# A change to a kernel

A Trainium2 kernel in raw Bass. Each change is traced through the code before it is run; then its result is given, and at the end why.

## The kernel

This version passes the check below. Parts that the changes do not touch are left out, as marked.

~~~python
from contextlib import ExitStack, contextmanager
import concourse.bass as bass
import numpy as np
from concourse import mybir
P = 128
B, T, D = 8, 256, 256
TILES = B * T // P
KT = D // P
E, FF = 8, 256
LN_EPS = 1e-5
F32 = mybir.dt.float32
BF16 = mybir.dt.bfloat16
# ... lines 13 to 21 left out
    def sem(name):
        taken.append(nc.alloc_semaphore(name=name))
        return taken[-1]
    c["sem"] = sem
# ... lines 26 to 28 left out
def constants(nc, c, sb, sem):
    c["ident"] = sb("ident", [P, P], F32)
# ... lines 31 to 34 left out
    ident, ones, mhalf, zrow = c["ident"], c["ones"], c["mhalf"], c["zrow"]
    with nc.Block() as block:
        @block.gpsimd
        def _(pool):
            pool.memset(ident[:, :], 0.0).then_inc(const_set, 1)
# ... lines 40 to 43 left out
            pool.affine_select(out=ident[:, :], in_=ident[:, :], compare_op=ALU.not_equal, fill=1.0, base=0,
# ... lines 45 to 60 left out
def layer_norm(nc, name, c, x_sb, xnT, extra=None, ssq=None, w_scale=None):
    n_ex = extra[0].shape[2] if extra else 0
    with ExitStack() as ctx:
        sb = lambda n, s, d=F32: ctx.enter_context(nc.sbuf_tensor(f"{name}_{n}", s, d))
        ps = lambda n, s, d=F32: ctx.enter_context(nc.psum_tensor(f"{name}_{n}", s, d))
        sem = lambda n: c["sem"](f"{name}_{n}")
# ... lines 67 to 87 left out
        with nc.Block() as block:
# ... lines 89 to 124 left out
            def _(pool):
                pool.wait_ge(mean_var_done, TILES)
                pool.tensor_scalar(vare[:, :], mv[:, :, 1], LN_EPS, None, ALU.add).then_inc(vare_done, 1)
# ... lines 128 to 130 left out
            def _(pe):
# ... lines 132 to 135 left out
                with pe.Fori(0, TILES // 2) as i:
                    for s in range(2):
                        pe.wait_ge(xn_done, 2 * i + s + 1)
                        pe.wait_ge(xT_copied, 4 * i)
                        for k in range(KT):
                            mm = pe.transpose(ps_t[s][:, k * P:(k + 1) * P], xn[:, s, k * P:(k + 1) * P],
                                              c["ident"][:, :])
# ... lines 143 to 152 left out
            def _(act):
                with act.Fori(0, TILES // 2) as i:
                    for s in range(2):
# ... lines 156 to 158 left out
                        act.copy(xT[:, s, :], ps_t[s][:, :]).then_inc(xT_copied, 1)
                        act.copy(xnT[:, :, bass.ds((2 * i + s) * P, P)],
                                 ps_t[s][:, :].rearrange("p (k t) -> p k t", k=KT)).then_inc(xT_copied, 1)
def router(nc, name, c, logits, wc, ssq=None, expert_scale=None):
    with ExitStack() as ctx:
        sb = lambda n, s, d=F32: ctx.enter_context(nc.sbuf_tensor(f"{name}_{n}", s, d))
        sem = lambda n: c["sem"](f"{name}_{n}")
# ... lines 166 to 171 left out
        before = sb("before", [P, E, E])
# ... lines 173 to 179 left out
        with nc.Block() as block:
# ... lines 181 to 185 left out
            def _(pool):
# ... lines 187 to 190 left out
                if ssq is not None:
                    pool.tensor_scalar(rs[:, :], ssq[:, :], 1e-6, None, ALU.add).then_inc(mask_set, 1)
# ... lines 193 to 199 left out
            def _(dve):
# ... lines 201 to 212 left out
                after(dve.tensor_reduce(mx[:, :], lg[:, :, :], AX.X, ALU.max))
# ... lines 214 to 224 left out
                after(dve.tensor_reduce(rank[:, :, :], ge[:, :, :, :], AX.X, ALU.add))
                after(dve.scalar_tensor_tensor(out=wc[:, :, :], in0=rank[:, :, :], scalar=2.0, in1=pe_[:, :, :],
                                               op0=ALU.is_lt, op1=ALU.mult))
                after(dve.tensor_reduce(den[:, :], wc[:, :, :], AX.X, ALU.add))
# ... lines 229 to 235 left out
def experts(nc, name, c, x_sb, xnT, wc, w_gu, w_dn, func):
    U = 4
    with ExitStack() as ctx:
        sb = lambda n, s, d=F32: ctx.enter_context(nc.sbuf_tensor(f"{name}_{n}", s, d))
        ps = lambda n, s, d=F32: ctx.enter_context(nc.psum_tensor(f"{name}_{n}", s, d))
        sem = lambda n: c["sem"](f"{name}_{n}")
# ... lines 242 to 254 left out
        with nc.Block() as block:
# ... lines 256 to 268 left out
            def _(pe):
                pe.wait_ge(w_loaded, 32 * E)
                with pe.Fori(0, TILES // 2) as i:
                    for s in range(2):
# ... lines 273 to 276 left out
                        with pe.Fori(0, E // U) as j:
# ... lines 278 to 284 left out
                            def turn(u):
                                pe.wait_ge(h_done, n0 + u + 3)
                                pe.wait_ge(hT_done, n0 + u)
                                for k in range(KT):
                                    mm = pe.transpose(ps_h[u % 2][:, k * P:(k + 1) * P], h[:, u % 2, k * P:(k + 1) * P],
                                                      c["ident"][:, :])
# ... lines 291 to 311 left out
            def _(act):
                act.sem_inc(hT_done, 1)
                with act.Fori(0, TILES // 2) as i:
                    for s in range(2):
                        with act.Fori(0, E // U) as j:
# ... lines 317 to 321 left out
                            def copy_hT(u):
                                act.wait_ge(h_turned, n0 + u + 1)
                                act.wait_ge(down_done, n0 + u - 1 if u >= 1 else n0)
                                act.copy(hT[:, u % 2, :], ps_h[u % 2][:, 0:FF]).then_inc(hT_done, 1)
# ... lines 326 to 333 left out
            def _(dve):
                dve.sem_inc(h_done, 2)
                with dve.Fori(0, TILES // 2) as i:
                    for s in range(2):
# ... lines 338 to 347 left out
                        dve.tensor_tensor(x_sb[:, 2 * i + s, :], ps_o[s][:, 0:D], x_sb[:, 2 * i + s, :],
                                          ALU.add).then_inc(x_added, 1)
# ... lines 350 to 367 left out
VH = HV // G
CH = T // P
LEVELS = 7
# ... lines 371 to 373 left out
def gdn_gates(nc, name, c, ba, ins, gates, gc_rows):
    with ExitStack() as ctx:
        sb = lambda n, s, d=F32: ctx.enter_context(nc.sbuf_tensor(f"{name}_{n}", s, d))
        ps = lambda n, s, d=F32: ctx.enter_context(nc.psum_tensor(f"{name}_{n}", s, d))
        sem = lambda n: c["sem"](f"{name}_{n}")
# ... lines 379 to 391 left out
        with nc.Block() as block:
# ... lines 393 to 420 left out
            def _(pe):
# ... lines 422 to 426 left out
                for a in range(4):
                    mm = pe.transpose(ps_r[:, a * P:(a + 1) * P], gc[:, 4 * a:4 * a + 4, :].rearrange("p t h -> p (t h)"),
                                      c["ident"][:, :])
                mm.then_inc(pe_step, 1)
            @block.vector
            def _(dve):
                dve.wait_ge(loaded, 32)
                dve.tensor_tensor(u[:, :, :], ba[:, :, HV:2 * HV], per_head(dtb), ALU.add).then_inc(dve_step, 1)
# ... lines 435 to 440 left out
                dve.tensor_tensor(g[:, :, :], g[:, :, :], au[:, :, :], ALU.add).then_inc(dve_step, 1)
# ... lines 442 to 454 left out
def gdn_main(nc, name, c, x_sb, xnT, ins, gates, gc_rows):
    with ExitStack() as ctx:
        sb = lambda n, s, d=F32: ctx.enter_context(nc.sbuf_tensor(f"{name}_{n}", s, d))
        ps = lambda n, s, d=F32: ctx.enter_context(nc.psum_tensor(f"{name}_{n}", s, d))
        sem = lambda n: c["sem"](f"{name}_{n}")
        beta, gc, eg, beg, kd = (gates[n] for n in ("beta", "gc", "eg", "beg", "kd"))
        ident = c["ident"]
        wq = sb("wq", [P, 2, KT, 3, 512])
        wz, wo = sb("wz", [P, 2, KT, 512]), sb("wo", [P, 2, VH, D])
# ... lines 464 to 466 left out
        neg_mask = sb("neg_mask", [P, LEVELS, 64])
        neg_mask0 = sb("neg_mask0", [P, P])
        eps_t, qk_scale = sb("eps_t", [P, CH, 4]), sb("qk_scale", [P, CH, 4])
        xb = sb("xb", [P, 2, KT, T])
# ... lines 471 to 478 left out
        X, XT = sb("X", [P, CH, VH, P]), sb("XT", [P, CH, VH, P])
        Y = sb("Y", [P, LEVELS - 1, CH, VH, P])
        sq = sb("sq", [P, CH, 512])
        ssq, r = sb("ssq", [P, CH, 4]), sb("r", [P, CH, 4])
        nrm = sb("nrm", [P, CH, 4, P])
        qkT = sb("qkT", [P, CH, 4, P])
        kdk = sb("kdk", [P, VH, P])
        vb = sb("vb", [P, CH, VH, P])
        vn = sb("vn", [P, CH, VH, P])
        S = sb("S", [P, VH, P])
        t1 = sb("t1", [P, VH, P])
        sz = sb("sz", [P, CH, VH, P])
        og = X
        oss, orr = sb("oss", [P, CH, VH]), sb("orr", [P, CH, VH])
        ogT = nrm
        PJ = [ps(f"PJ{k}", [P, 512]) for k in range(2)]
        IY = [ps(f"IY{k}", [P, 512]) for k in range(2)]
        IX = [ps(f"IX{k}", [P, 512]) for k in range(2)]
        GB = [ps(f"GB{k}", [P, 512]) for k in range(2)]
        const_loaded, const_set, w_ready = sem("const_loaded"), sem("const_set"), sem("w_ready")
        wq_loaded, wzo_loaded, wo_scaled = sem("wq_loaded"), sem("wzo_loaded"), sem("wo_scaled")
        gcb_loaded = [sem(f"gcb_loaded{k}") for k in range(2)]
        x_loaded = [sem(f"x_loaded{k}") for k in range(2)]
# ... lines 502 to 515 stand in the diff
        M_done, A_done, X0_step, Y_masked, kdk_done, r1_step, sz_done = (
            sem("M_done"), sem("A_done"), sem("X0_step"), sem("Y_masked"), sem("kdk_done"), sem("r1_step"), sem("sz_done"))
        og_step, oss_done, orr_step, orr_done, ogn_done, x_added, zeroed = (
            sem("og_step"), sem("oss_done"), sem("orr_step"), sem("orr_done"), sem("ogn_done"), sem("x_added"), sem("zeroed"))
        heads4 = lambda t, cc: t[:, cc, :, :].rearrange("p u n -> p (u n)")
        cols = lambda bank: bank[:, :].rearrange("p (u n) -> p u n", u=4)
        def channels(bank, m):
            return bank[:, :].rearrange("p (k h w n) -> p k h w n", k=2, h=2, w=2)[:, m // 2, :, m % 2, :]
        def blocks(t, cc, l, odd):
            return t[:, cc, :, :].rearrange("p u (n w b) -> p u n w b", w=2, b=1 << l)[:, :, :, odd, :]
        def split(bank, l, odd):
            return bank[:, :].rearrange("p (u n w b) -> p u n w b", u=VH, w=2, b=1 << l)[:, :, :, odd, :]
        def packed(bank_half, l):
            return bank_half.rearrange("p (u n b) -> p u n b", u=VH, b=1 << l)
        def run(eng, one):
            with eng.Fori(0, NG) as g:
                with eng.Fori(0, B // 2 - 1) as h:
                    one(g * B + h * 2, g, h * 2, 0, g * (B // 2) + h, g, h * 2 + 1, False)
                    one(g * B + h * 2 + 1, g, h * 2 + 1, 1, g * (B // 2) + h, g, h * 2 + 2, False)
                one(g * B + B - 2, g, B - 2, 0, g * (B // 2) + B // 2 - 1, g, B - 1, False)
                one(g * B + B - 1, g, B - 1, 1, g * (B // 2) + B // 2 - 1, g + 1, 0, True)
        NL = LEVELS - 1
        with nc.Block() as block:
            @block.sync
            def _(sp):
                def load_x(b1, g1, s1):
                    sp.dma_start(xb[:, s1, :, :], xnT[:, :, bass.ds(b1 * T, T)]).then_inc(x_loaded[s1], 16)
                    sp.dma_start(xt[:, s1, :, :], xnT[:, :, bass.ds(b1 * T + (g1 % 2) * P, P)]).then_inc(x_loaded[s1], 16)
                def load_weights(g1):
                    sp.dma_start(wq[:, g1 % 2, :, :, :], ins["gdn_wq"][g1]).then_inc(wq_loaded, 16)
                    sp.dma_start(wz[:, g1 % 2, :, :], ins["gdn_wz"][g1]).then_inc(wzo_loaded, 16)
                    sp.dma_start(wo[:, g1 % 2, :, :], ins["gdn_wo"][g1]).then_inc(wzo_loaded, 16)
# ... lines 548 to 553 left out
                def one(i, g, b, s, pair, gn, bn, last):
# ... lines 555 to 559 left out
                    sp.wait_ge(z_done, i * 2)
# ... lines 561 to 570 left out
                sp.wait_ge(wzo_loaded, 32 * (NG + 1))
                sp.wait_ge(x_loaded[0], 32 * (1 + NG * (B // 2)))
            @block.gpsimd
            def _(pool):
# ... lines 575 to 585 left out
                pool.memset(Y[:, :, :, :, :], 0.0).then_inc(zeroed, 1)
                pool.wait_ge(const_set, 7)
                pool.wait_ge(const_loaded, 64)
                def one(i, g, b, s, pair, gn, bn, last):
# ... lines 590 to 592 left out
                    for cc in range(CH):
                        gci = gc[:, b * 2 + cc, bass.ds(g * VH, VH)].unsqueeze(2)
                        for t, m in ((dl, mask_lo), (du, mask_up)):
# ... lines 596 to 599 left out
                            pool.tensor_tensor(t[:, cc, :, :], t[:, cc, :, :], bcast(m[:, :].unsqueeze(1), [P, VH, P]),
                                               ALU.add).then_inc(decayed, 1)
                    pool.wait_ge(ssq_done, i * 2 + 2)
                    pool.tensor_tensor(ssq[:, :, :], ssq[:, :, :], eps_t[:, :, :], ALU.add).then_inc(r_step, 1)
# ... lines 604 to 614 left out
                    for cc in range(CH):
                        pool.wait_ge(M_done, i * 2 + cc + 1)
                        pool.tensor_tensor(X[:, cc, :, :], dl[:, cc, :, :], bcast(neg_mask0[:, :].unsqueeze(1), [P, VH, P]),
                                           ALU.mult).then_inc(X0_step, 1)
                        pool.wait_ge(X0_step, i * 4 + 2 * cc + 1)
                        pool.tensor_tensor(X[:, cc, :, :], X[:, cc, :, :], bcast(ident[:, :].unsqueeze(1), [P, VH, P]),
                                           ALU.add).then_inc(X0_step, 1)
                    for cc in range(CH):
                        pool.wait_ge(oss_done, i * 2 + cc + 1)
                        pool.tensor_tensor(oss[:, cc, :], oss[:, cc, :], eps_t[:, cc, :], ALU.add).then_inc(orr_step, 1)
# ... lines 625 to 633 left out
            def _(pe):
                def proj(i1, g1, s1, k):
                    if k >= 2:
                        pe.wait_ge(raw_copied, i1 * 4 + k - 1)
                    for kt in range(KT):
                        lhs = xt[:, s1, kt, :] if k < 2 else xb[:, s1, kt, (k - 2) * P:(k - 1) * P]
                        mm = pe.matmul(PJ[k % 2][:, :], lhs, wq[:, g1 % 2, kt, min(k, 2), :],
                                       start=(kt == 0), stop=(kt == KT - 1))
# ... lines 642 to 644 left out
                for k in range(4):
                    proj(0, 0, 0, k)
                pe.wait_ge(const_loaded, 64)
                pe.wait_ge(zeroed, 2)
                def one(i, g, b, s, pair, gn, bn, last):
                    i1, s1 = i + 1, 1 - s
                    def turn_qk(cc):
                        pe.wait_ge(conv_done, i * 4 + 2)
                        pe.wait_ge(vn_copied, i * 2)
                        pe.wait_ge(ogT_copied, i * 2)
                        for m in range(4):
                            mm = pe.transpose(channels(GB[cc], m), qkv[:, s, m, cc * P:(cc + 1) * P], ident[:, :])
                        mm.then_inc(qk_turned, 1)
                    def turn_v(cc):
                        pe.wait_ge(conv_done, i * 4 + 4)
                        pe.wait_ge(x_added, i)
                        for m in range(4):
                            mm = pe.transpose(channels(IX[cc], m), qkv[:, s, 4 + m, cc * P:(cc + 1) * P], ident[:, :])
                        mm.then_inc(v_turned, 1)
                    def turn_back(cc):
                        pe.wait_ge(nrm_done, i * 2 + cc + 1)
# ... lines 666 to 671 stand in the diff
                        pe.wait_ge(wq_loaded, (g + 2) * 16)
                    pe.wait_ge(x_loaded[s1], (pair + 1) * 32 if s1 else (pair + 2) * 32)
                    pe.wait_ge(raw_copied, i * 4 + 4)
                    pe.wait_ge(sz_done, i * 2)
                    proj(i1, gn, s1, 0)
                    turn_v(0)
                    turn_v(1)
                    proj(i1, gn, s1, 1)
                    turn_back(0)
                    turn_back(1)
                    proj(i1, gn, s1, 2)
                    pe.wait_ge(qkT_copied, i * 2 + 2)
                    pe.wait_ge(og_step, i * 3)
                    for n, (bank, m0, done) in enumerate(((IY[0], 2, kk_done), (IY[1], 0, qk_done))):
                        for cc in range(CH):
                            for kh in range(2):
                                mm = pe.matmul(bank[:, (2 * cc + kh) * P:(2 * cc + kh + 1) * P], qkT[:, cc, 2 + kh, :],
                                               qkT[:, cc, m0 + kh, :], start=True, stop=True)
                        mm.then_inc(done, 1)
                    proj(i1, gn, s1, 3)
                    for cc in range(CH):
                        pe.wait_ge(X0_step, i * 4 + 2 * cc + 2)
                        pe.wait_ge(A_done, i * 2 + 2)
                        for u in range(VH):
                            mm = pe.transpose(IY[cc][:, u * P:(u + 1) * P], X[:, cc, u, :], ident[:, :])
# ... lines 697 to 703 stand in the diff
                                               blocks(XT, cc, l, 1)[:, u, :, :], start=True, stop=True)
                            mm.then_inc(y_done, 1)
# ... lines 706 to 736 stand in the diff
                    pe.wait_ge(kdk_done, i + 1)
# ... lines 738 to 744 stand in the diff
                    four(GB[0], lambda u: XT[:, 1, u, :], lambda u: vb[:, 1, u, :]).then_inc(vn_done, 1)
                    pe.wait_ge(vn_copied, i * 2 + 2)
                    four(IY[1], lambda u: du[:, 1, u, :], lambda u: vn[:, 1, u, :]).then_inc(o_done, 1)
                    for cc, bank in enumerate((GB[1], IX[0])):
                        pe.wait_ge(ogn_done, i * 2 + cc + 1)
                        for u in range(VH):
                            mm = pe.transpose(bank[:, u * P:(u + 1) * P], og[:, cc, u, :], ident[:, :])
                        mm.then_inc(og_turned, 1)
                    for cc in range(CH):
                        pe.wait_ge(ogT_copied, i * 2 + cc + 1)
                        pe.wait_ge(og_step, i * 3 + 3)
                        pe.wait_ge(wo_scaled, g + 1)
                        for u in range(VH):
                            mm = pe.matmul(IX[1][:, cc * D:(cc + 1) * D], ogT[:, cc, u, :], wo[:, g % 2, u, :],
                                           start=(u == 0), stop=(u == VH - 1))
                    mm.then_inc(out_done, 1)
                run(pe, one)
            @block.scalar
            def _(act):
                def copy_raw(i1, k):
                    act.wait_ge(proj_done, i1 * 4 + k + 1)
                    act.copy(raw[:, 2 * k:2 * k + 2, TAPS - 1:], PJ[k % 2][:, :].rearrange("p (m t) -> p m t", m=2)
                             ).then_inc(raw_copied, 1)
                def tanh(i1, k):
                    act.wait_ge(conv_step, i1 * 32 + 8 * k + 8)
                    act.wait_ge(conv_done, i1 * 4 + k)
                    act.activation(th[:, :, :], cv[:, 2 * k:2 * k + 2, :], ACT.Tanh).then_inc(tanh_done, 1)
                act.wait_ge(zeroed, 2)
                for k in range(4):
                    copy_raw(0, k)
                for k in range(4):
                    tanh(0, k)
                def one(i, g, b, s, pair, gn, bn, last):
                    i1 = i + 1
                    for cc in range(CH):
                        act.wait_ge(qk_turned, i * 2 + cc + 1)
                        act.activation(sq[:, cc, :], GB[cc][:, :], ACT.Square).then_inc(squared, 1)
                    copy_raw(i1, 0)
                    for n, (t, cc) in enumerate(((dl, 0), (du, 0), (dl, 1), (du, 1))):
                        act.wait_ge(decayed, i * 4 + n + 1)
                        act.activation(heads4(t, cc), heads4(t, cc), ACT.Exp,
                                       scale=(-1.0 if t is dl else 1.0)).then_inc(exped, 1)
                        if n == 0:
                            copy_raw(i1, 1)
                    for cc in range(CH):
                        act.wait_ge(back_turned, i * 2 + cc + 1)
                        act.copy(qkT[:, cc, :, :].rearrange("p m n -> p (m n)"), GB[cc][:, :]).then_inc(qkT_copied, 1)
                    copy_raw(i1, 2)
# ... lines 793 to 814 stand in the diff
                        act.wait_ge(og_step, i * 3 + (1 if cc == 0 else 3))
                        act.activation(sq[:, cc, :], heads4(og, cc), ACT.Square, scale=float(DH) ** -0.5
                                       ).then_inc(og_squared, 1)
                    for cc, bank in enumerate((GB[1], IX[0])):
                        act.wait_ge(og_turned, i * 2 + cc + 1)
                        act.copy(heads4(ogT, cc), bank[:, :]).then_inc(ogT_copied, 1)
                run(act, one)
            @block.vector
            def _(dve):
                def conv_tap(i1, g1, k, j, m):
                    t = 2 * k + m
                    n = 8 * k + 2 * (TAPS - 1 - j) + m
                    w = cw[:, g1, t, j:j + 1]
                    if j == TAPS - 1:
                        if m == 0:
                            dve.wait_ge(raw_copied, i1 * 4 + k + 1)
                        dve.tensor_scalar(cv[:, t, :], raw[:, t, j:j + T], w, None, ALU.mult).then_inc(conv_step, 1)
                    else:
                        dve.wait_ge(conv_step, i1 * 32 + n - 1)
                        dve.scalar_tensor_tensor(out=cv[:, t, :], in0=raw[:, t, j:j + T], scalar=w, in1=cv[:, t, :],
                                                 op0=ALU.mult, op1=ALU.add).then_inc(conv_step, 1)
                def conv_end(i1, k, s1):
                    dve.wait_ge(tanh_done, i1 * 4 + k + 1)
                    dve.scalar_tensor_tensor(out=qkv[:, s1, 2 * k:2 * k + 2, :], in0=th[:, :, :], scalar=1.0,
                                             in1=cv[:, 2 * k:2 * k + 2, :], op0=ALU.add, op1=ALU.mult).then_inc(conv_done, 1)
                def conv_pieces(i1, g1, s1):
                    pieces = []
                    for k in range(4):
                        for j in range(TAPS - 1, -1, -1):
                            for m in range(2):
                                pieces.append((conv_tap, i1, g1, k, j, m))
                        pieces.append((conv_end, i1, k, s1))
                    order = []
                    for k in range(4):
                        taps = pieces[9 * k:9 * k + 8]
                        order += taps[:4] + ([pieces[9 * k - 1]] if k else []) + taps[4:]
                    return order + [pieces[35]]
# ... lines 852 to 856 left out
                def one(i, g, b, s, pair, gn, bn, last):
                    i1, s1 = i + 1, 1 - s
                    bt = lambda t, cc: t[:, b * 2 + cc, bass.ds(g * VH, VH)]
                    for cc in range(CH):
                        dve.wait_ge(squared, i * 2 + cc + 1)
                        dve.tensor_reduce(ssq[:, cc, :], sq[:, cc, :].rearrange("p (m n) -> p m n", m=4), AX.X,
                                          ALU.add).then_inc(ssq_done, 1)
                    for cc in range(CH):
                        dve.wait_ge(v_turned, i * 2 + cc + 1)
                        dve.wait_ge(vn_done, i * 2)
                        dve.tensor_tensor(vb[:, cc, :, :], cols(IX[cc]), bcast(bt(beta, cc).unsqueeze(2), [P, VH, P]),
                                          ALU.mult).then_inc(vb_done, 1)
                    for cc in range(CH):
                        dve.wait_ge(r_done, i + 1)
                        dve.wait_ge(kdk_done, i)
                        dve.tensor_tensor(nrm[:, cc, :, :], cols(GB[cc]), bcast(r[:, cc, :].unsqueeze(2), [P, 4, P]),
                                          ALU.mult).then_inc(nrm_done, 1)
                    dve.wait_ge(kk_done, i + 1)
                    for cc in range(CH):
                        dve.wait_ge(exped, i * 4 + 2 * cc + 1)
                        for u in range(VH):
                            mm = dve.scalar_tensor_tensor(
                                out=dl[:, cc, u, :], in0=IY[0][:, (2 * cc + u // 2) * P:(2 * cc + u // 2 + 1) * P],
                                scalar=beta[:, b * 2 + cc, bass.ds(g * VH + u, 1)], in1=dl[:, cc, u, :],
                                op0=ALU.mult, op1=ALU.mult)
                        mm.then_inc(M_done, 1)
                    dve.wait_ge(qk_done, i + 1)
                    for cc in range(CH):
                        dve.wait_ge(exped, i * 4 + 2 * cc + 2)
                        dve.tensor_tensor(du[:, cc, :, :].rearrange("p (k w) n -> p k w n", k=2),
                                          bcast(cols(IY[1])[:, 2 * cc:2 * cc + 2, :].unsqueeze(2), [P, 2, 2, P]),
# ... lines 888 to 907 stand in the diff
                                             op0=ALU.mult, op1=ALU.mult).then_inc(og_step, 1)
                    dve.wait_ge(ks_done, i + 1)
                    dve.tensor_tensor(t1[:, :, :], cols(IX[0]), bcast(bt(beg, 1).unsqueeze(2), [P, VH, P]),
                                      ALU.mult).then_inc(r1_step, 1)
                    dve.wait_ge(r1_step, i * 2 + 1)
                    dve.tensor_tensor(vb[:, 1, :, :], vb[:, 1, :, :], t1[:, :, :], ALU.subtract).then_inc(r1_step, 1)
# ... lines 914 to 919 stand in the diff
                    dve.wait_ge(o_done, i * 2 + 2)
                    dve.wait_ge(og_step, i * 3 + 2)
                    dve.wait_ge(r1_step, i * 2 + 2)
                    dve.tensor_tensor(t1[:, :, :].rearrange("p u n -> p (u n)"), IY[1][:, :], heads4(og, 1),
                                      ALU.add).then_inc(w_ready, 1)
                    dve.wait_ge(w_ready, i + 2)
                    dve.scalar_tensor_tensor(out=og[:, 1, :, :], in0=t1[:, :, :], scalar=0.5, in1=sz[:, 1, :, :],
                                             op0=ALU.mult, op1=ALU.mult).then_inc(og_step, 1)
                    dve.wait_ge(og_squared, i * 2 + 2)
                    dve.tensor_reduce(oss[:, 1, :], sq[:, 1, :].rearrange("p (m n) -> p m n", m=4), AX.X,
                                      ALU.add).then_inc(oss_done, 1)
                    for cc in range(CH):
                        dve.wait_ge(orr_done, i * 2 + cc + 1)
                        dve.wait_ge(og_step, i * 3 + 3)
                        dve.tensor_tensor(og[:, cc, :, :], og[:, cc, :, :], bcast(orr[:, cc, :].unsqueeze(2), [P, VH, P]),
                                          ALU.mult).then_inc(ogn_done, 1)
                    dve.wait_ge(out_done, i + 1)
                    xs = x_sb[:, bass.ds(b * 2, 2), :]
                    dve.tensor_tensor(xs, IX[1][:, :].rearrange("p (c d) -> p c d", c=CH), xs, ALU.add).then_inc(x_added, 1)
                def scale_wo(g):
                    dve.wait_ge(wzo_loaded, (g + 1) * 32)
# ... lines 941 to 960 left out
def gdn_layouts(a):
# ... lines 962 to 982 left out
    m = np.zeros((P, LEVELS, 64), np.float32)
    for l in range(LEVELS):
# ... lines 985 to 1006 left out
def stack_q(nc, name, c, xnT, w_dram, b_dram, q_parts):
    NC = B * T // 512
    with ExitStack() as ctx:
        sb = lambda n, s, d=F32: ctx.enter_context(nc.sbuf_tensor(f"{name}_{n}", s, d))
        ps = lambda n, s, d=F32: ctx.enter_context(nc.psum_tensor(f"{name}_{n}", s, d))
        sem = lambda n: c["sem"](f"{name}_{n}")
# ... lines 1013 to 1017 left out
        bank = [ps(f"bank{m}", [P, 512]) for m in range(2)]
# ... lines 1019 to 1021 left out
        with nc.Block() as block:
# ... lines 1023 to 1035 left out
            def _(pe):
                pe.wait_ge(loaded, 16 if b_dram is None else 32)
                with pe.Fori(0, NC) as n:
                    for m in range(KT):
                        pe.wait_ge(qf_done, n * KT)
                        for kt in range(KT):
                            mm = pe.matmul(bank[m][:, :], w[:, kt, m * P:(m + 1) * P],
                                           xnT[:, kt, bass.ds(n * 512, 512)], start=(kt == 0), stop=(kt == KT - 1))
                        mm.then_inc(q_done, 1)
            @block.vector
            def _(dve):
                dve.wait_ge(loaded, 16 if b_dram is None else 32)
                with dve.Fori(0, NC) as n:
                    for m in range(KT):
# ... lines 1050 to 1052 left out
                        else:
                            dve.tensor_scalar(qf[:, :], bank[m][:, :], bias[:, m:m + 1], None, ALU.add).then_inc(qf_done, 1)
# ... lines 1055 to 1059 left out
def xattn0(nc, name, c, x_sb, ins):
# ... lines 1061 to 1066 left out
    with ExitStack() as ctx:
        sb = lambda n, s, d=F32: ctx.enter_context(nc.sbuf_tensor(f"{name}_{n}", s, d))
        ps = lambda n, s, d=F32: ctx.enter_context(nc.psum_tensor(f"{name}_{n}", s, d))
        sem = lambda n: c["sem"](f"{name}_{n}")
# ... lines 1071 to 1118 left out
        assert max(AT) < NU
# ... lines 1120 to 1132 left out
        with nc.Block() as block:
# ... lines 1134 to 1176 left out
            def _(pool):
# ... lines 1178 to 1180 left out
                def one(b, s, pair, more):
                    pool.wait_ge(ln_done, b + 1)
                    pool.tensor_tensor(rstd[:, :], mv[:, :, 1], eps_t[:, :], ALU.add).then_inc(rstd_step, 1)
# ... lines 1184 to 1187 left out
            def _(pe):
                def piece(b1, k):
# ... lines 1190 to 1196 left out
                    if kind == "k":
                        for kt in range(KT):
                            mm = pe.matmul(bank[:, 0:w], wk[:, kt, what * P:(what + 1) * P], ctxc[:, n % 2, kt, 0:w],
                                           start=(kt == 0), stop=(kt == KT - 1))
                    else:
                        for a, j in enumerate(what):
                            r = rows_of(j)
                            for kt in range(KT):
                                mm = pe.matmul(bank[0:r, a * D:(a + 1) * D], ctxc[:, n % 2, kt, j * P - k0:j * P - k0 + r],
                                               wv[:, kt, :], start=(kt == 0), stop=(kt == KT - 1))
# ... lines 1207 to 1210 left out
                def one(b, s, pair, more):
# ... lines 1212 to 1252 left out
                    for t in range(CH):
                        for kt in range(KT):
                            mm = pe.transpose(bank[:, t * D + kt * P:t * D + (kt + 1) * P], av[:, t, kt * P:(kt + 1) * P],
                                              c["ident"][:, :])
                    mm.then_inc(av_turned, 1)
                    pe.wait_ge(avT_copied, b + 1)
                    for t in range(CH):
                        for kt in range(KT):
                            mm = pe.matmul(KV[1][:, t * D:(t + 1) * D], avT[:, t, kt * P:(kt + 1) * P], wo[:, kt, :],
                                           start=(kt == 0), stop=(kt == KT - 1))
# ... lines 1263 to 1278 left out
            def _(dve):
# ... lines 1280 to 1283 left out
                dve.tensor_scalar(off[:, :, :], off[:, :, :], -CLIP, None, ALU.add).then_inc(prep, 1)
# ... lines 1285 to 1287 left out
                def take(b1, s1, k):
# ... lines 1289 to 1292 left out
                    if kind == "k":
                        nk = b1 * NK + kcount[k]
                        dve.wait_ge(parts_stored, (b1 * len(CHUNKS) + n) * 16)
                        dve.tensor_scalar(kf[:, 0:w], bank[:, 0:w], bk[:, what:what + 1], None, ALU.add).then_inc(kv_taken, 1)
# ... lines 1297 to 1300 left out
                    else:
                        for a, j in enumerate(what):
                            r = rows_of(j)
                            mm = dve.tensor_tensor(vv[0:r, s1, j, :, 0:HD],
                                                   bank[0:r, a * D:(a + 1) * D].rearrange("p (h d) -> p h d", d=HD),
                                                   bv[0:r, :].rearrange("p (h d) -> p h d", d=HD), ALU.add)
# ... lines 1307 to 1309 left out
                def one(b, s, pair, more):
# ... lines 1311 to 1330 left out
                    dve.tensor_scalar(tot[:, :, :], tot[:, :, :], 1e-8, None, ALU.add).then_inc(n_step, 1)
# ... lines 1332 to 1347 left out
                    dve.tensor_tensor(dt_[:, :, :], KV[1][:, :].rearrange("p (t d) -> p t d", t=CH),
                                      bcast(bo[:, :].unsqueeze(1), [P, CH, D]), ALU.add).then_inc(d_step, 1)
# ... lines 1350 to 1356 left out
                    dve.tensor_tensor(xg[:, :, :], x_sb[:, bass.ds(b * 2, 2), :], bcast(lbeta[:, :].unsqueeze(1), [P, CH, D]),
                                      ALU.add).then_inc(xg_step, 1)
# ... lines 1359 to 1370 left out
                    dve.tensor_tensor(x_sb[:, bass.ds(b * 2, 2), :], xg[:, :, :], dt_[:, :, :], ALU.add).then_inc(x_added, 1)
# ... lines 1372 to 1401 left out
def attn1_main(nc, name, c, x_sb, vx, ins, parts):
    with ExitStack() as ctx:
        sb = lambda n, s, d=F32: ctx.enter_context(nc.sbuf_tensor(f"{name}_{n}", s, d))
        ps = lambda n, s, d=F32: ctx.enter_context(nc.psum_tensor(f"{name}_{n}", s, d))
        sem = lambda n: c["sem"](f"{name}_{n}")
# ... lines 1407 to 1435 left out
        with nc.Block() as block:
# ... lines 1437 to 1456 left out
            def _(pe):
                pe.wait_ge(loaded, 32)
                def one(b, s, pair):
# ... lines 1460 to 1468 left out
                    def turn(u):
# ... lines 1470 to 1473 left out
                        for k in range(4):
                            for kt in range(CH):
                                mm = pe.transpose(TR[:, k, kt * P:(kt + 1) * P], es[:, u % 2, k, kt * P:(kt + 1) * P],
                                                  c["ident"][:, :])
                        mm.then_inc(turned, 1)
                    def values(u):
# ... lines 1480 to 1488 left out
                        for k in range(4):
                            hh = quad * 4 + k
                            for kt in range(CH):
                                mm = pe.matmul(PV[g % 2][:, hh * 17:hh * 17 + 17], pT[:, u % 2, k, kt * P:(kt + 1) * P],
                                               vb[:, s, kt, hh, :], start=False, stop=False, skip_group_check=True)
# ... lines 1494 to 1507 left out
                    for t in range(CH):
                        for kt in range(KT):
                            mm = pe.transpose(TR[:, t, kt * P:(kt + 1) * P], res[:, t, kt * P:(kt + 1) * P],
                                              c["ident"][:, :])
                    mm.then_inc(res_turned, 1)
                    pe.wait_ge(resT_copied, b + 1)
                    for t in range(CH):
                        for kt in range(KT):
                            mm = pe.matmul(TR[:, 2 + t, :], resT[:, t, kt * P:(kt + 1) * P], wo[:, kt, :],
                                           start=(kt == 0), stop=(kt == KT - 1))
# ... lines 1518 to 1520 left out
            def _(act):
                def one(b, s, pair):
# ... lines 1523 to 1525 left out
                    def copy_pT(u):
                        act.wait_ge(turned, b * NU + u + 1)
                        act.wait_ge(used, b * NU + u - 1 if u else b * NU)
                        act.copy(pT[:, u % 2, :, :], TR[:, :, :]).then_inc(pT_copied, 1)
# ... lines 1530 to 1535 left out
                    act.copy(resT[:, :, :], TR[:, 0:2, :]).then_inc(resT_copied, 1)
                run(act, one)
            @block.vector
            def _(dve):
# ... lines 1540 to 1544 left out
                def one(b, s, pair):
                    def shift(u):
                        dve.wait_ge(scored, b * NU + u + 1)
                        dve.tensor_reduce(mx[:, u % 2, :], SC[u % 2][:, :, :], AX.X, ALU.max).then_inc(maxed, 1)
# ... lines 1549 to 1552 left out
                    def take(g):
# ... lines 1554 to 1567 left out
                        if a:
                            dve.tensor_tensor(res[:, t, :], res[:, t, :], tmp[:, :], ALU.add).then_inc(res_done, 2)
# ... lines 1570 to 1579 left out
                    dve.tensor_tensor(xs, TR[:, 2:4, :], xs, ALU.add).then_inc(x_added, 1)
# ... lines 1581 to 1591 left out
def xattn1(nc, name, c, x_sb, ins):
    with ExitStack() as ctx:
        sb = lambda n, s, d=F32: ctx.enter_context(nc.sbuf_tensor(f"{name}_{n}", s, d))
        ps = lambda n, s, d=F32: ctx.enter_context(nc.psum_tensor(f"{name}_{n}", s, d))
        sem = lambda n: c["sem"](f"{name}_{n}")
# ... lines 1597 to 1625 left out
        CH = T // P
# ... lines 1627 to 1635 left out
        with nc.Block() as block:
# ... lines 1637 to 1657 left out
            def _(pe):
                def queries(b, s):
                    pe.wait_ge(q_ready, b)
                    for m in range(KT):
                        for kt in range(KT):
                            mm = pe.matmul(QB[:, m * T:(m + 1) * T], wq[:, kt, m * P:(m + 1) * P],
                                           xnT[:, kt, bass.ds(b * T, T)], start=(kt == 0), stop=(kt == KT - 1))
# ... lines 1665 to 1672 left out
                def turn(b, s, t, g):
                    i = b * CH + t
                    pe.wait_ge(attT_copied, i * NG_ + g - 1 if g else i * NG_)
                    for a, j in enumerate(GROUPS[g]):
                        r = rows_of(j)
                        mm = pe.transpose(TB[g % 2][0:r, a * P:(a + 1) * P], att[:, t, j * P:j * P + r], c["ident"][:, :])
# ... lines 1679 to 1693 left out
                def one(b, s, pair, more):
                    for t in range(CH):
# ... lines 1696 to 1711 left out
                        for k in range(KT):
                            mm = pe.transpose(OB[:, D + k * P:D + (k + 1) * P], o_sb[:, k * P:(k + 1) * P], c["ident"][:, :])
# ... lines 1714 to 1720 left out
            def _(act):
# ... lines 1722 to 1728 left out
                def scores(b, t):
                    i = b * CH + t
                    for n, (k0, w) in enumerate(CHUNKS):
                        act.wait_ge(scored, i * NCH + n + 1)
                        act.copy(s_sb[:, t, k0:k0 + w], SC[n][:, 0:w]).then_inc(s_copied, 1)
# ... lines 1734 to 1736 left out
                def one(b, s, pair, more):
                    for t in range(CH):
# ... lines 1739 to 1748 left out
                        for g, tiles in enumerate(GROUPS):
# ... lines 1750 to 1754 left out
                            act.copy(attT[0:r, tiles[0]:tiles[0] + n, :],
# ... lines 1756 to 1760 left out
                        act.copy(oT[:, :], OB[:, D:2 * D]).then_inc(oT_copied, 1)
                run(act, one)
            @block.vector
            def _(dve):
# ... lines 1765 to 1768 left out
                dve.scalar_tensor_tensor(out=mixed[:, :], in0=dbeta[:, :], scalar=alpha[:, 0:1], in1=scal[:, 1:2],
                                         op0=ALU.mult, op1=ALU.add).then_inc(coef_step, 1)
# ... lines 1771 to 1793 left out
                def one(b, s, pair, more):
                    for t in range(CH):
# ... lines 1796 to 1810 left out
                        dve.tensor_tensor(x_sb[:, i, :], OB[:, 0:D], x_sb[:, i, :], ALU.add).then_inc(x_added, 1)
# ... lines 1812 to 1823 left out
        sem = lambda n: c["sem"](n)
# ... lines 1825 to 1869 left out
~~~

## The check

Each version is built for the chip and then run in the instruction-level simulator with its race detector on. The run must end, and the outputs must be finite and agree with the reference within bounds. A version can fail by a data race, a semaphore race, a deadlock, NaN or inf, wrong values, a read of memory that it has not written, or a refusal by the build. The simulator fills memory that was never written with NaN and refuses most reads of bytes that still belong to an earlier tile. The race detector takes semaphore waits and drains, with what follows from them, as order. Queue order serves between TensorE's matmuls and transposes, except in the row-tile case below; on another engine it does not order a compute instruction's write after an earlier compute instruction's read, whatever the distance. It also counts as data races, when nothing orders them, two engines on one PSUM bank and 32-partition quadrant, reads included; two matmuls from different row tiles of one tiling mode into one bank and quadrant; and two Pool instructions in which different Q7 cores both read or both write the same 16 partitions, the cores being counted from each operand's start partition. A wait on an engine's compute instruction covers its earlier compute instructions. Most reads of SBUF or PSUM bytes last written under another tensor's name are refused, padding included.

## Change 1, to the kernel above

~~~diff
--- before.py
+++ after.py
@@ -502,14 +502,15 @@
         decayed, diffs = sem("decayed"), sem("diffs")
         proj_done, z_done, qk_turned, v_turned, back_turned = (
             sem("proj_done"), sem("z_done"), sem("qk_turned"), sem("v_turned"), sem("back_turned"))
-        kk_done, qk_done, x0_turned, y_done, xx_done = (
-            sem("kk_done"), sem("qk_done"), sem("x0_turned"), sem("y_done"), sem("xx_done"))
+        kk_done, qk_done, x0_turned, y_done, dxt_done, dx_done = (
+            sem("kk_done"), sem("qk_done"), sem("x0_turned"), sem("y_done"), sem("dxt_done"), sem("dx_done"))
+        xt_merged, x_merged = sem("xt_merged"), sem("x_merged")
         vn_done, s_done, ks_done, qs_done, o_done, og_turned, out_done = (
             sem("vn_done"), sem("s_done"), sem("ks_done"), sem("qs_done"), sem("o_done"), sem("og_turned"), sem("out_done"))
         raw_copied, tanh_done, squared, qkT_copied, exped = (
             sem("raw_copied"), sem("tanh_done"), sem("squared"), sem("qkT_copied"), sem("exped"))
-        xt_copied, x_copied, vn_copied, S_copied, ztanh_done, og_squared, ogT_copied = (
-            sem("xt_copied"), sem("x_copied"), sem("vn_copied"), sem("S_copied"), sem("ztanh_done"),
+        x0t_copied, vn_copied, S_copied, ztanh_done, og_squared, ogT_copied = (
+            sem("x0t_copied"), sem("vn_copied"), sem("S_copied"), sem("ztanh_done"),
             sem("og_squared"), sem("ogT_copied"))
         conv_step, conv_done, ssq_done, r_step, r_done, nrm_done, vb_done = (
             sem("conv_step"), sem("conv_done"), sem("ssq_done"), sem("r_step"), sem("r_done"), sem("nrm_done"), sem("vb_done"))
@@ -666,6 +667,14 @@
                         for m in range(4):
                             mm = pe.transpose(GB[cc][:, m * P:(m + 1) * P], nrm[:, cc, m, :], ident[:, :])
                         mm.then_inc(back_turned, 1)
+                    def z(cc):
+                        if cc == 0:
+                            pe.wait_ge(wzo_loaded, (g + 1) * 32)
+                        pe.wait_ge(raw_copied, i * 4 + 4 + 3 + cc)
+                        for kt in range(KT):
+                            mm = pe.matmul(PJ[cc][:, :], xb[:, s, kt, cc * P:(cc + 1) * P], wz[:, g % 2, kt, :],
+                                           start=(kt == 0), stop=(kt == KT - 1))
+                        mm.then_inc(z_done, 1)
                     turn_qk(0)
                     turn_qk(1)
                     if last:
@@ -697,7 +706,10 @@
                         mm.then_inc(x0_turned, 1)
                     for l in range(1, LEVELS):
                         for cc in range(CH):
-                            pe.wait_ge(xt_copied, i * (2 * LEVELS) + 2 * (l - 1) + cc + 1)
+                            if l == 1:
+                                pe.wait_ge(x0t_copied, i * 2 + cc + 1)
+                            else:
+                                pe.wait_ge(xt_merged, i * (2 * NL) + 2 * (l - 2) + cc + 1)
                             for u in range(VH):
                                 mm = pe.matmul(IY[cc][:, u * 64:(u + 1) * 64].rearrange("p (n b) -> p n b", b=1 << l),
                                                dl[:, cc, u, :],
@@ -706,31 +718,26 @@
                         for cc in range(CH):
                             pe.wait_ge(Y_masked, i * (2 * NL) + 2 * (l - 1) + cc + 1)
                             if l > 1:
-                                pe.wait_ge(x_copied, i * (2 * (NL - 1)) + 2 * (l - 2) + cc + 1)
+                                pe.wait_ge(x_merged, i * (2 * (NL - 1)) + 2 * (l - 2) + cc + 1)
                             for u in range(VH):
-                                pe.matmul(IX[cc][:, u * P:(u + 1) * P], X[:, cc, u, :], ident[:, :], is_transpose=True,
-                                          start=True, stop=False)
-                                mm = pe.matmul(split(IX[cc], l, 1)[:, u, :, :], X[:, cc, u, :],
-                                               blocks(Y[:, l - 1, :, :, :], cc, l, 1)[:, u, :, :], start=False, stop=True)
+                                mm = pe.matmul(IX[cc][:, u * 64:(u + 1) * 64].rearrange("p (n b) -> p n b", b=1 << l),
+                                               X[:, cc, u, :], blocks(Y[:, l - 1, :, :, :], cc, l, 1)[:, u, :, :],
+                                               start=True, stop=True)
+                            mm.then_inc(dxt_done, 1)
                             if l < LEVELS - 1:
                                 for u in range(VH):
-                                    pe.matmul(GB[cc][:, u * P:(u + 1) * P], XT[:, cc, u, :], ident[:, :],
-                                              is_transpose=True, start=True, stop=False)
-                                    mm = pe.matmul(split(GB[cc], l, 0)[:, u, :, :], Y[:, l - 1, cc, u, :],
-                                                   blocks(X, cc, l, 0)[:, u, :, :], start=False, stop=True)
-                            mm.then_inc(xx_done, 1)
-                    pe.wait_ge(wzo_loaded, (g + 1) * 32)
-                    for cc in range(CH):
-                        pe.wait_ge(raw_copied, i * 4 + 4 + 3 + cc)
-                        for kt in range(KT):
-                            mm = pe.matmul(PJ[cc][:, :], xb[:, s, kt, cc * P:(cc + 1) * P], wz[:, g % 2, kt, :],
-                                           start=(kt == 0), stop=(kt == KT - 1))
-                        mm.then_inc(z_done, 1)
+                                    mm = pe.matmul(IX[cc][:, 256 + u * 64:256 + (u + 1) * 64].rearrange(
+                                                       "p (n b) -> p n b", b=1 << l),
+                                                   Y[:, l - 1, cc, u, :], blocks(X, cc, l, 0)[:, u, :, :],
+                                                   start=True, stop=True)
+                                mm.then_inc(dx_done, 1)
+                        if l in (1, 2):
+                            z(l - 1)
                     def four(bank, lhs, rhs, start=True, stop=True):
                         for u in range(VH):
                             mm = pe.matmul(bank[:, u * P:(u + 1) * P], lhs(u), rhs(u), start=start, stop=stop)
                         return mm
-                    pe.wait_ge(xt_copied, i * (2 * LEVELS) + 2 * NL + 1)
+                    pe.wait_ge(xt_merged, i * (2 * NL) + 2 * (NL - 1) + 1)
                     pe.wait_ge(vb_done, i * 2 + 2)
                     four(GB[0], lambda u: XT[:, 0, u, :], lambda u: vb[:, 0, u, :]).then_inc(vn_done, 1)
                     pe.wait_ge(vn_copied, i * 2 + 1)
@@ -738,7 +745,7 @@
                     four(GB[1], lambda u: kdk[:, u, :], lambda u: vn[:, 0, u, :]).then_inc(s_done, 1)
                     four(IY[0], lambda u: du[:, 0, u, :], lambda u: vn[:, 0, u, :]).then_inc(o_done, 1)
                     pe.wait_ge(S_copied, i + 1)
-                    pe.wait_ge(xt_copied, (i + 1) * (2 * LEVELS))
+                    pe.wait_ge(xt_merged, (i + 1) * (2 * NL))
                     four(IX[0], lambda u: qkT[:, 1, 2 + u // 2, :], lambda u: S[:, u, :]).then_inc(ks_done, 1)
                     four(IX[1], lambda u: qkT[:, 1, u // 2, :], lambda u: S[:, u, :]).then_inc(qs_done, 1)
                     pe.wait_ge(r1_step, i * 2 + 2)
@@ -793,22 +800,17 @@
                     copy_raw(i1, 3)
                     for cc in range(CH):
                         act.wait_ge(x0_turned, i * 2 + cc + 1)
-                        act.copy(heads4(XT, cc), IY[cc][:, :]).then_inc(xt_copied, 1)
-                    for l in range(1, LEVELS):
-                        for cc in range(CH):
-                            act.wait_ge(xx_done, i * (2 * NL) + 2 * (l - 1) + cc + 1)
-                            act.copy(blocks(XT, cc, l, 1), split(IX[cc], l, 1)).then_inc(xt_copied, 1)
-                            if l < LEVELS - 1:
-                                act.copy(blocks(X, cc, l, 0), split(GB[cc], l, 0)).then_inc(x_copied, 1)
-                        if l >= 2 and l - 2 < 4:
-                            tanh(i1, l - 2)
+                        act.copy(heads4(XT, cc), IY[cc][:, :]).then_inc(x0t_copied, 1)
                     for cc in range(CH):
+                        tanh(i1, cc)
                         act.wait_ge(z_done, i * 2 + cc + 1)
                         act.activation(heads4(sz, cc), PJ[cc][:, :], ACT.Tanh, scale=0.5).then_inc(ztanh_done, 1)
+                    tanh(i1, 2)
                     act.wait_ge(vn_done, i * 2 + 1)
                     act.copy(heads4(vn, 0), GB[0][:, :]).then_inc(vn_copied, 1)
                     act.wait_ge(s_done, i + 1)
                     act.copy(S[:, :, :].rearrange("p u n -> p (u n)"), GB[1][:, :]).then_inc(S_copied, 1)
+                    tanh(i1, 3)
                     act.wait_ge(vn_done, i * 2 + 2)
                     act.copy(heads4(vn, 1), GB[0][:, :]).then_inc(vn_copied, 1)
                     for cc in range(CH):
@@ -888,20 +890,33 @@
                                           du[:, cc, :, :].rearrange("p (k w) n -> p k w n", k=2), ALU.mult
                                           ).then_inc(A_done, 1)
                     pieces = conv_pieces(i1, gn, s1)
+                    def some_pieces(n):
+                        for _ in range(n):
+                            f, *a = pieces.pop(0)
+                            f(*a)
                     for l in range(1, LEVELS):
                         for cc in range(CH):
                             dve.wait_ge(y_done, i * (2 * NL) + 2 * (l - 1) + cc + 1)
                             dve.tensor_tensor(blocks(Y[:, l - 1, :, :, :], cc, l, 1), packed(IY[cc][:, 0:256], l),
                                               bcast(neg_mask[:, l, :].rearrange("p (n b) -> p n b", b=1 << l).unsqueeze(1),
                                                     [P, VH, 64 >> l, 1 << l]), ALU.mult).then_inc(Y_masked, 1)
-                            for _ in range(3):
-                                f, *a = pieces.pop(0)
-                                f(*a)
-                    assert not pieces
-                    for cc in range(CH):
-                        dve.wait_ge(ztanh_done, i * 2 + cc + 1)
-                        dve.scalar_tensor_tensor(out=heads4(sz, cc), in0=heads4(sz, cc), scalar=1.0, in1=PJ[cc][:, :],
-                                                 op0=ALU.add, op1=ALU.mult).then_inc(sz_done, 1)
+                            some_pieces(2)
+                        for cc in range(CH):
+                            dve.wait_ge(dxt_done, i * (2 * NL) + 2 * (l - 1) + cc + 1)
+                            dve.tensor_tensor(blocks(XT, cc, l, 1), packed(IX[cc][:, 0:256], l), blocks(XT, cc, l, 1),
+                                              ALU.add).then_inc(xt_merged, 1)
+                            if l < LEVELS - 1:
+                                dve.wait_ge(dx_done, i * (2 * (NL - 1)) + 2 * (l - 1) + cc + 1)
+                                dve.tensor_tensor(blocks(X, cc, l, 0), packed(IX[cc][:, 256:512], l),
+                                                  blocks(X, cc, l, 0), ALU.add).then_inc(x_merged, 1)
+                            if cc == 0:
+                                some_pieces(1)
+                        if l == LEVELS - 2:
+                            for cc in range(CH):
+                                dve.wait_ge(ztanh_done, i * 2 + cc + 1)
+                                dve.scalar_tensor_tensor(out=heads4(sz, cc), in0=heads4(sz, cc), scalar=1.0,
+                                                         in1=PJ[cc][:, :], op0=ALU.add, op1=ALU.mult).then_inc(sz_done, 1)
+                    some_pieces(5)
                     dve.wait_ge(o_done, i * 2 + 1)
                     dve.wait_ge(sz_done, i * 2 + 1)
                     dve.scalar_tensor_tensor(out=heads4(og, 0), in0=IY[0][:, :], scalar=0.5, in1=heads4(sz, 0),
@@ -914,6 +929,8 @@
                     dve.wait_ge(qs_done, i + 1)
                     dve.tensor_tensor(og[:, 1, :, :], cols(IX[1]), bcast(bt(eg, 1).unsqueeze(2), [P, VH, P]),
                                       ALU.mult).then_inc(og_step, 1)
+                    some_pieces(1)
+                    assert not pieces
                     dve.wait_ge(og_squared, i * 2 + 1)
                     dve.tensor_reduce(oss[:, 0, :], sq[:, 0, :].rearrange("p (m n) -> p m n", m=4), AX.X,
                                       ALU.add).then_inc(oss_done, 1)
~~~

### Trace

1. The diff, hunk by hunk.
- Semaphores: `xx_done`, `xt_copied`, `x_copied` go; `dxt_done`, `dx_done`, `xt_merged`, `x_merged`, `x0t_copied` come.
- PE: new `z(cc)` holds the gate projection into `PJ[cc]`.
- PE: the Y matmul waits on `x0t_copied` (l = 1) or `xt_merged` (l > 1).
- PE: the level updates lose their identity transposes. The XT delta goes to `IX[cc][:, u*64:(u+1)*64]`, and the X delta to `IX[cc][:, 256+u*64:...]` instead of `GB[cc]`. `z(l-1)` runs after l = 1, 2.
- PE: the two later `xt_copied` waits become `xt_merged` waits.
- ACT: the level copies go; `tanh(i1, k)` is spread among the z tanh and the `vn`/`S` copies.
- DVE: new merges add `IX[cc][:, 0:256]` into XT and `IX[cc][:, 256:512]` into X; conv pieces are redistributed; the `sz` product moves into level `LEVELS - 2`.
- DVE: one last `some_pieces(1)` and `assert not pieces`.

2. Constants and piece count. `LEVELS = 7`, `NL = 6`, `CH = 2`; `u=4` views give VH = 4. The old loop popped 6 × 2 × 3 = 36 pieces. The new code pops 2 + 2 + 1 = 5 per level, 30 in all, then 5, then 1, which is 36. The assert holds.

3. Shapes and operands. At l = 1, `packed(IX[cc][:, 0:256], 1)` is [P, 4, 32, 2] and `blocks(XT, cc, 1, 1)` is [P, 4, 128/4 = 32, 2]. At l = 6 both are [P, 4, 1, 64]. Each merge has one PSUM input and one SBUF input on DVE, all fp32. Each delta matmul writes 64 fp32 columns inside one bank. These operands are legal.

4. Counts on the new semaphores. `dxt_done` and `xt_merged` rise 12 per trip; `dx_done` and `x_merged` rise 10 (l = 1..5).
- Trip 0, l = 2, cc = 0: PE waits `xt_merged >= 1`, the l = 1, cc = 0 merge. `x_merged >= 1` is likewise the l = 1, cc = 0 X merge.
- Trip 0, l = 6, cc = 1: `xt_merged >= 2*4+2 = 10`, the l = 5, cc = 1 merge. `x_merged >= 10` is its last value.
- After the loop: `xt_merged >= 11` (l = 6, cc = 0), then `>= 12`.
- Trip i shifts these by 12i and 10i. Every wait has exactly one matching increment, so the counts agree.

5. The bank `IX[cc]`. It is `ps(f"IX{k}", [P, 512])` in fp32, 2048 bytes per partition, so one bank. Both halves now live in it, on all 128 partitions. PE, trip 0, l = 1, cc = 0:
- four matmuls into columns 0:64, 64:128, 128:192, 192:256, then `mm.then_inc(dxt_done, 1)` gives `dxt_done = 1`;
- with no wait in between, four matmuls into `IX[cc][:, 256 + u * 64:256 + (u + 1) * 64]`, then `dx_done = 1`.

DVE, same trip: `dve.wait_ge(dxt_done, ... + cc + 1)` is a wait for 1, and then it reads `packed(IX[cc][:, 0:256], l)`. The wait on `dx_done` comes only after that instruction, before the second merge.

Is the first merge's read of `IX[0]` ordered against the PE writes to columns 256:512? Consider the PE side first. The waits before those writes are `Y_masked >= 1` and, for l > 1, `x_merged` of level l − 1. Neither comes after the level-l XT merge, so the read is not ordered before the writes.

Now the DVE side, for a wait that covers the `dx_done` matmuls. DVE's waits before the merge are `y_done >= 1, 2`, the waits inside `some_pieces`, and `dxt_done >= 1`.
- `y_done >= 2` is raised by Y matmuls that precede both delta groups.
- The first four pieces are `conv_tap`s. They wait on `raw_copied >= i1*4+1` and on `conv_step`. The `raw_copied` wait leads back to `proj(i1, gn, s1, 0)`, which is far earlier on PE.
- `dxt_done >= 1` covers PE only up to the fourth XT-delta matmul.

Nothing orders the two accesses. The Trainium skill, PSUM — Partial Sum Buffer, states that a TensorE write and a VectorE read on one bank and quadrant collide even at disjoint columns, and the check counts this as a data race. In the old code the X update went to `GB[cc]`, and the single `xx_done` came after both groups.

For cc = 1 the same holds: `dxt_done >= 2` covers the XT group only. The `dx_done >= 1` wait passed just before covers cc = 0 only. The conflict repeats for l = 1..5, both cc, every trip. At l = 6 no second group exists. This is a PSUM bank race, first met in trip 0 at l = 1.

6. Reuse of `IX[cc]` across levels. The level-l writes wait `x_merged` of level l − 1, the last DVE read of that bank. At l = 1, `Y_masked` comes after DVE's `vb` read of `IX[cc]` on the same engine, and the wait covers it. The later `four(IX[0], ...)` waits `xt_merged >= 12`. Reuse is ordered.

7. In-place merge into X. The X merge waits `dx_done`, which covers both PE groups that read `X[:, cc]`. The XT merge waits `dxt_done`, which comes after the Y matmul's read of XT. ACT's write of XT reaches the merge through `x0t_copied`, then `y_done`. At l > 1 the earlier XT merge reaches it through `xt_merged`, then `y_done`. No gap here.

8. `z(cc)` and `PJ`. Trip 0: `z(0)` waits `raw_copied >= 7`, which is `copy_raw(1, 2)` out of `PJ[0]`. `z(1)` waits for 8, `copy_raw(1, 3)` out of `PJ[1]`. DVE reads `PJ[cc]` after `ztanh_done`, and the next `proj` waits `sz_done >= i*2`. Those lines close it.

9. Deadlock between tanh and pieces. The order list puts `conv_end(0)` at index 12, `conv_end(1)` at 21, `conv_end(2)` at 30 and `conv_end(3)` at 35.
- `tanh(i1, 0)` needs taps 0–7, issued by level 2; index 12 falls in level 3.
- ACT's z tanh 0 needs `z(0)`, after level 1.
- `tanh(i1, 1)` needs the k = 1 taps, ending at index 16 (level 4); index 21 falls in level 5.
- The `sz` step at the end of level 5 needs z tanh 1, which follows `tanh(i1, 1)` and is available.
- `tanh(i1, 2)` needs index 25 (level 6); index 30 comes after the loop.
- `tanh(i1, 3)` needs index 34, issued before the `o_done` wait. It follows the `S` copy, which needs only PE work after `xt_merged >= 11`. Index 35 comes after `qs_done`.

No cycle forms.

10. Values. The delta plus the old block equals the old transpose-then-accumulate result. Each `start=True` group is a single matmul, so cleared written-bits cost nothing. The arithmetic is unchanged.

11. Weighing. The counts, shapes, values and wait chains hold. The one fault is in step 5: DVE's read of `IX[cc][:, 0:256]` after `dxt_done` alone is unordered with PE's writes to `IX[cc][:, 256:512]` in the same bank. The missing order does not depend on the schedule and appears in trip 0, level 1. The forecast is a data race by PSUM bank conflict.

Verdict before the run: it fails with a data race (chance of passing: 4 in 100).

### Result

The version failed with a data race.

~~~text
PsumBankConflict: PSUM bank conflict (core 0): DVE READ(gdn_m_IX0) and the earlier PE WRITE(gdn_m_IX0) both use PSUM bank 4, partitions 0-31, and nothing orders them: the earlier instruction is PE instruction #142 and engine DVE is only synchronized with PE instructions through #138.
Prior Instruction I-1149 :  PE Matmult out=[dt.float32@gdn_m_IX0_set+448:[[512, 128], [1, 64]]] in=[dt.float32@gdn_m_X_set+384:[[1024, 128], [4, 32], [1, 2]], dt.float32@gdn_m_Y_set+384:[[6144, 128], [1, 128]]] start_tensor_calc=True stop_tensor_calc=True tile_size=(128, 128) tile_position=(0, 0)  update:S[gdn_m_dx_done]++1
Current Instruction I-3439 : DVE TensorTensor wait:S[gdn_m_dxt_done]>=R[DVE_tmp_3387] out=[dt.float32@gdn_m_XT_set+2:[[1024, 128], [4, 128], [1, 2]]] in=[dt.float32@gdn_m_IX0_set:[[512, 128], [1, 256]], dt.float32@gdn_m_XT_set+2:[[1024, 128], [4, 128], [1, 2]]] op=AluOpType.add  update:S[gdn_m_xt_merged]++1
~~~

## Trying a fix

Step 5 found it: I-3439 reads `gdn_m_IX0` after `dxt_done`, synchronized through PE #138, while PE #142 (I-1149, offset 448, `dx_done`) writes the same bank. The XT merge must also follow `dx_done`; moving that wait keeps the delta layout and adds no bank.

~~~diff
--- before.py
+++ after.py
@@ -904,8 +904,9 @@
                         for cc in range(CH):
                             dve.wait_ge(dxt_done, i * (2 * NL) + 2 * (l - 1) + cc + 1)
+                            if l < LEVELS - 1:
+                                dve.wait_ge(dx_done, i * (2 * (NL - 1)) + 2 * (l - 1) + cc + 1)
                             dve.tensor_tensor(blocks(XT, cc, l, 1), packed(IX[cc][:, 0:256], l), blocks(XT, cc, l, 1),
                                               ALU.add).then_inc(xt_merged, 1)
                             if l < LEVELS - 1:
-                                dve.wait_ge(dx_done, i * (2 * (NL - 1)) + 2 * (l - 1) + cc + 1)
                                 dve.tensor_tensor(blocks(X, cc, l, 0), packed(IX[cc][:, 256:512], l),
                                                   blocks(X, cc, l, 0), ALU.add).then_inc(x_merged, 1)
~~~

For l = 1 to 5 both PE groups on `IX[cc]` end before either merge reads it; l = 6 has one group and skips the wait. The next writes follow `x_merged`, which covers both reads. PE needs no merge of level l to raise `dx_done`, so no cycle forms, and the counts stay 12 and 10 per trip. What remains is a hidden fault in the moved tanh and gate work or in left-out waits; a pass is likely. Chance of passing: 88 in 100.

The patched version passed the check.

The run confirms that the race is gone in the simulator once the first merge also waits for `dx_done`; the patched version was not run on a chip. The patch cures the fault. It gives up the overlap of the XT merge with the X-delta matmuls on the same bank for l = 1 to 5, and that overlap was the fault. Another place to mend is the X delta's destination: `GB[cc]`, which the kernel used before the change, would keep the two deltas in separate banks.

## Why change 1 failed

The check counts two engines on one PSUM bank and quadrant as a data race when nothing orders them. The Trainium skill, PSUM — Partial Sum Buffer, gives the same for the chip: a TensorE write and a VectorE read collide even at disjoint columns, raising `PSUM_COLLISION`, and the colliding read mostly returns wrong data. On a chip the fault is therefore real whenever the two accesses overlap in time. Before the change the X update had its own bank, `GB[cc]`, and one `xx_done` came after both groups.

The trace in hindsight. Step 5 decided it: it sized `IX[cc]` as one bank and found that `dxt_done` covers PE only through the XT-delta matmuls. One clause is false on recount: step 9 says the `S` copy needs only PE work after `xt_merged >= 11`, but the matmuls that raise `s_done` also come after waits on `vb_done`, on `vn_copied` from ACT's first `vn` copy, and on `kdk_done`. Its conclusion, no cycle, stands, since the patched version keeps these waits and ends. Step 2 took VH = 4 from the `u=4` views because the values of HV and G are left out; the message's last write, at +448 = 256 + 3·64, agrees with u = 3. Step 9 assumed four taps, also left out, consistent with the eight tap pieces per k. The patched version keeps the counts, piece order and `z` placement, which bears out steps 2, 4, 8 and 10, and step 9's conclusion, in the simulator.

To carry over. When two matmul groups with separate completion semaphores are packed into one PSUM bank, check that every access by another engine is ordered, before or after, against every TensorE write to the same bank and 32-partition quadrant; disjoint columns give no protection.
